# A change to a kernel

A Trainium2 kernel in Tile. Each change is traced through the code before it is run; then its result is given, and at the end why.

## The kernel

This version passes the check below. Parts that the changes do not touch are left out, as marked.

~~~python
import itertools
import math
from contextlib import ExitStack
import numpy as np
import concourse.bass as bass
import concourse.tile as tile
from concourse import mybir
# ... lines 8 to 13 stand in the diff
PSUM = bass.MemoryType.PSUM
P = 128
D = 256
T = 1024
NT = T // P
EPS = 1e-5
MASKED = 1e30
TOP = 3e38
NH, HD, DR = 16, 16, 32
NPAIR = NH // 2
KD = HD + DR
VW = HD + 1
SCALE = 1.0 / math.sqrt(HD + DR)
QS = -SCALE
LOW, HIGH = 1e-30, 1e10
TURN = 1e17
DEPTH, HEADS, DH, WINDOW = 2, 8, 64, 128
INNER = HEADS * DH
HID = int(D * 4 * 2 / 3)
HCH = [(i, min(P, HID - i)) for i in range(0, HID, P)]
NHC = len(HCH)
CH = 512
NCH = T // CH
class Evacuate:
    def __init__(self, nc, pattern):
        self.nc, self.pattern, self.n = nc, pattern, 0
    def __call__(self, out, in_):
# ... lines 41 to 44 left out
        else:
            self.nc.scalar.copy(out, in_)
# ... lines 47 to 74 left out
):
    nc = tc.nc
    B = x.shape[0]
    const = ctx.enter_context(tc.tile_pool(name="const", bufs=1))
    dram = ctx.enter_context(tc.tile_pool(name="dram", bufs=1, space=bass.MemoryType.DRAM))
    ident = const.tile([P, P], F32, name="ident")
    make_identity(nc, ident)
    half = const.tile([P, 16], F32, name="half")
    nc.gpsimd.memset(half, -0.5)
    x2d = [dram.tile([P, NT, D], F32, tag=f"x2d{b}", name=f"x2d{b}") for b in range(B)]
# ... lines 85 to 88 left out
    def norm_some(xt, n, dst, off, wide, tag, small, psum, evac, b):
# ... lines 90 to 95 left out
        nc.vector.tensor_scalar(ve, mv[:, :, 1], EPS, None, ALU.add)
        rstd = small.tile([P, n], F32, tag="rstd", name=f"rstd{b}")
        rsqrt(rstd, ve, n)
        for g in range(n // 4):
            xn = wide.tile([P, 4, D], F32, tag=tag, name=f"xn{b}_{g}")
            for i in range(4):
                t = 4 * g + i
                nc.vector.tensor_scalar(
                    xn[:, i, :], xt[:, t, :], mv[:, t, 0:1], rstd[:, t : t + 1], ALU.subtract, ALU.mult
                )
            for c in range(2):
                ps = psum.tile([P, 512], F32, tag="mm", name=f"psn{b}_{g}_{c}")
                for i in range(4):
                    nc.tensor.transpose(ps[:, i * P : (i + 1) * P], xn[:, i, c * P : (c + 1) * P], ident)
                evac(dst[:, c, off + g * 512 : off + (g + 1) * 512], ps)
    def mla(ctx: ExitStack, verdict):
        wp = ctx.enter_context(tc.tile_pool(name="w_mla", bufs=1))
        p1 = ctx.enter_context(tc.tile_pool(name="p1", bufs=1))
        even = ctx.enter_context(tc.tile_pool(name="even", bufs=1))
        xp = ctx.enter_context(tc.tile_pool(name="x_mla", bufs=3))
        odd = ctx.enter_context(tc.tile_pool(name="odd", bufs=1))
        late = ctx.enter_context(tc.tile_pool(name="late", bufs=1))
        small = ctx.enter_context(tc.tile_pool(name="small1", bufs=2))
# ... lines 119 to 121 left out
        psum = banks.enter_context(tc.tile_pool(name="psum1", bufs=2, space=PSUM))
        ctx.callback(banks.close)
        shared = None
        def two_banks(name):
            pool = pscore if shared is None else next(shared)
            return pool.tile([P, 2, 512], F32, tag="sc", name=name)
        def bank(name):
            if shared is None:
                return psum.tile([P, 512], F32, tag="mm", name=name)
            return two_banks(name)[:, 0, :]
        of = (even, odd)
        on_v, on_a = Evacuate(nc, "v"), Evacuate(nc, "a")
        HALF = [slice(n * 512, (n + 1) * 512) for n in range(2)]
        def load_x(b):
            xt = xp.tile([P, NT, D], F32, tag="x", name=f"x{b}")
# ... lines 137 to 142 left out
        QUARTER = [slice(32 * n, 32 * n + 32) for n in range(4)]
# ... lines 144 to 146 left out
        def flip(out, t):
            nc.tensor.transpose(out, t, ident)
        first = load_x(0)
        wkvd = wp.tile([P, 2, P], F32, name="wkvd")
        nc.scalar.dma_start(wkvd, W_kv_down.rearrange("(c p) d -> p c d", p=P))
        wqrope = wp.tile([P, 2, DR], F32, name="wqrope")
        wkrope = wp.tile([P, DR], F32, name="wkrope")
        nc.scalar.dma_start(wqrope, W_q_rope.rearrange("(c p) d -> p c d", p=P))
        nc.scalar.dma_start(wkrope, W_k_rope)
        tab = wp.tile([P, 2, T], F32, name="tab")
        nc.scalar.dma_start(tab, rope_tab)
        wqnat = wp.tile([P, 2, D], F32, name="wqnat")
        nc.sync.dma_start(wqnat, W_q.rearrange("(c p) d -> p c d", p=P))
        wknat = wp.tile([P, D], F32, name="wknat")
        nc.sync.dma_start(wknat, W_k_up)
        wv = wp.tile([P, D], F32, name="wv")
        nc.sync.dma_start(wv, W_v_up)
        wout = late.tile([P, 2, D], F32, name="wout")
        for e in range(2):
            for r in range(4):
                lo = 32 * r + HD * e
                nc.sync.dma_start(
                    wout[lo : lo + HD],
                    W_o.rearrange("(m e r p) d -> e r p m d", m=2, e=2, r=4)[e, r],
                )
        wqr = wp.tile([P, 2, P], F32, name="wqr")
        wkr = wp.tile([P, 1, P], F32, name="wkr")
        HR = DR // 2
        for dst, src, plain in ((wqr, wqrope, (1, 1, 0, 0)), (wkr, wkrope.unsqueeze(1), (1, 0, 1, 0))):
            for n, same in enumerate(plain):
# ... lines 177 to 198 stand in the diff
            nc.gpsimd.memset(t[:, :, : NH * VW].rearrange("p t (h d) -> p t h d", d=VW)[..., HD:], 1.0)
            nc.gpsimd.memset(t[:, :, NH * VW :], 1.0)
            vs.append(t)
        ers = [late.tile([P, 1280 + 2048 * c], F32, name=f"er{c}") for c in range(2)]
        most = wp.tile([P, B * 12], F32, name="most")
        least = wp.tile([P, B * 12], F32, name="least")
# ... lines 205 to 211 stand in the diff
                b = self.b
                if part == 0:
                    if n == 0:
                        self.found = []
                    self.mv = small.tile([P, 4, 2], F32, tag="mv", name=f"mv{b}_{n}")
                mv = self.mv
                st = small.tile([P, 2, 6], F32, tag="bnst", name=f"bnst{b}_{n}_{part}")
                for i in range(2):
                    nc.vector.bn_stats(st[:, i], self.x[:, 4 * n + 2 * part + i, :])
                for i in range(2):
                    nc.vector.bn_aggr(mv[:, 2 * part + i, :], st[:, i])
                if part == 0:
                    return
                ve = small.tile([P, 4], F32, tag="ve", name=f"ve{b}_{n}")
                nc.vector.tensor_scalar(ve, mv[:, :, 1], EPS, None, ALU.add)
                rstd = small.tile([P, 4], F32, tag="rstd", name=f"rstd{b}_{n}")
                rsqrt(rstd, ve, 4)
                self.found.append((mv, rstd))
            def normalise(self, n, part):
                mv, rstd = self.found[n]
                if part == 0:
                    if n == 0:
                        self.xn = []
                    self.xn.append(p1.tile([P, 4, D], F32, tag="xn", name=f"xn{self.b}_{n}", bufs=3))
                xn = self.xn[n]
                for i in (2 * part, 2 * part + 1):
                    nc.vector.tensor_scalar(
                        xn[:, i, :], self.x[:, 4 * n + i, :], mv[:, i, 0:1], rstd[:, i : i + 1],
                        ALU.subtract, ALU.mult,
                    )
            def turn(self, n, c):
                if n == c == 0:
                    self.xnT = p1.tile([P, 2, T], F32, tag="xnT", name=f"xnT{self.b}")
                    self.xnc = [self.xnT[:, 0, :], self.xnT[:, 1, :]]
                ps = bank(f"psn{self.b}_{n}_{c}")
                for i in range(4):
                    flip(ps[:, i * P : (i + 1) * P], self.xn[n][:, i, c * P : (c + 1) * P])
                on_a(self.xnT[:, c, HALF[n]], ps)
            def dense(self, name, ws, rhs, n, c, part):
                first, end = c == 0 and not part, c == len(ws) - 1 and part != 0
                if first:
                    self.sums[name, n] = bank(f"{name}{self.b}_{n}")
                ps = self.sums[name, n]
                cols = slice(0, 512) if part is None else slice(256 * part, 256 * part + 256)
                times(ps[:, cols], ws[c], rhs[c][:, HALF[n]][:, cols], first, end)
                return self.sums.pop((name, n)) if end else None
            def down(self, n, c, part=None):
                if n == c == 0 and not part:
                    self.ckvT = p1.tile([P, T], F32, tag="ckvT", name=f"ckvT{self.b}")
                ps = self.dense("psc", [wkvd[:, 0, :], wkvd[:, 1, :]], self.xnc, n, c, part)
                if ps is not None:
                    on_a(self.ckvT[:, HALF[n]], ps)
            def rope_q(self, n, c, part=None):
                if n == c == 0 and not part:
                    self.rq = p1.tile([P, T], F32, tag="rq", name=f"rq{self.b}")
                ps = self.dense("psrq", [wqr[:, 0, :], wqr[:, 1, :]], self.xnc, n, c, part)
                if ps is not None:
                    nc.vector.tensor_tensor(self.rq[:, HALF[n]], ps, tab[:, 0, HALF[n]], ALU.mult)
            def rope_k(self, n, part=None):
                if n == 0 and not part:
                    self.rk = p1.tile([P, T], F32, tag="rk", name=f"rk{self.b}")
# ... lines 273 to 296 stand in the diff
                    self.sums["psv"] = bank(f"psv{self.b}_{g}")
                ps = self.sums["psv"]
                for i in range(2) if part is None else (part,):
                    t = 2 * g + i
                    times(ps[:, i * D : (i + 1) * D], self.ckvT[:, t * P : (t + 1) * P], wv, True, True)
                if part == 0:
                    return
                on_a(
                    self.v[:, 2 * g : 2 * g + 2, : NH * VW].rearrange("p a (h d) -> p a h d", h=NH)[..., :HD],
                    ps.rearrange("p (a h d) -> p a h d", a=2, h=NH),
                )
            def block(self, c, kb):
                q0 = max(c * 512, kb * P)
                w = (c + 1) * 512 - q0
                at = 0
                for i in list(range(4 * c + 1)) + [4 * c + 1, 4 * c + 3, 4 * c + 2]:
                    if i == kb:
                        break
                    at += (c + 1) * 512 - max(c * 512, i * P)
                return q0, w, ers[c][:, at : at + w]
            def rotary(self, c, kb):
                q0, w, er = self.block(c, kb)
                ps = bank(f"psR{self.b}_{c}_{kb}")
                times(ps[:, :w], self.rk[:, kb * P : (kb + 1) * P], self.rq[:, q0 : q0 + w], True, True)
                n = 12 * self.b + 8 * (1 - c) + kb
                nc.scalar.activation(er, ps[:, :w], AF.Exp, scale=SCALE, accum_out=most[:, n : n + 1])
                nc.scalar.activation(ps[:, :w], ps[:, :w], AF.Exp, scale=-SCALE, accum_out=least[:, n : n + 1])
                if q0 == kb * P:
                    nc.gpsimd.affine_select(
                        out=er[:, :P], in_=er[:, :P], pattern=[[1, P]],
                        compare_op=ALU.is_ge, fill=0.0, base=0, channel_multiplier=-1,
                    )
            def start(self):
                b = self.b
                self.rs = small.tile([P, 2, 4, 16], F32, tag="rs", name=f"rs{b}")
                self.acc, self.onat, self.oTs, self.adds = {}, {}, {}, {}
            def scores(self, key, parts):
                two = [two_banks(f"sc{self.b}_{key}_{i}") for i in range(2)]
# ... lines 335 to 346 stand in the diff
                    pt = late.tile([P, 2, 512], F32, tag="pt", name=f"pt{self.b}_{key}_{i}", bufs=6)
                    nc.scalar.activation(pt, sc, AF.Exp, scale=SCALE)
                    pts.append(pt)
                return pts
            def turned(self, parts, pts):
                c, g, kb = parts[0]
                _, w, er = self.block(c, kb)
                if len(parts) == 2 and parts[1][1] == g:
                    er = ers[c][:, sum(512 for i in range(4 * c + 1)) :][:, :512]
                    w = 512
                er = er.unsqueeze(1)
                for pt in pts:
                    t = pt.rearrange("p j (s w) -> p (j s) w", w=w)
                    nc.vector.tensor_tensor(t, t, er.to_broadcast([P, 1024 // w, w]), ALU.mult)
            def values(self, parts, pts):
                lo, ended = 0, []
                for c, g, kb in parts:
                    q0, w, _ = self.block(c, kb)
                    if kb == 0:
                        self.acc[g] = pacc.tile([P, 512], F32, tag=f"acc{g % 2}", name=f"acc{self.b}_{c}_{g}")
                    for n in range(4):
                        h = 4 * g + n
                        nc.tensor.matmul(
                            self.acc[g][32 * n : 32 * n + 32, q0 - c * 512 :],
                            self.v[:, kb, h * VW : h * VW + 32], pts[n // 2][:, n % 2, lo : lo + w],
                            start=(kb == 0), stop=(kb == 4 * c + 3),
                        )
                    lo += w
                    if kb == 4 * c + 3:
                        oT = late.tile([P, 512], F32, tag="oaT", name=f"oaT{self.b}_{c}_{g}", bufs=2)
                        on_a(oT, self.acc.pop(g))
                        ended.append((c, g, oT))
                return ended
            def finished(self, c, g, oT):
                nat = late.tile([P, 16, 32], F32, tag="onat", name=f"onat{self.b}_{c}_{g}", bufs=3)
                nc.vector.transpose(nat.rearrange("p b d -> p (b d)"), oT)
                r = self.rs[:, c, g]
                nc.vector.reciprocal(r, nat[:, :, HD])
                e = g % 2
                if e == 0:
                    self.onat[c, g // 2] = nat
                nc.vector.tensor_tensor(
                    self.onat[c, g // 2][:, :, HD * e : HD * e + HD], nat[:, :, :HD],
                    r.unsqueeze(2).to_broadcast([P, 16, HD]), ALU.mult,
                )
            def turn_back(self, c, g):
                if g % 2:
                    t = late.tile([P, 512], F32, tag="oT", name=f"oT{self.b}_{c}_{g}", bufs=3)
                    nc.vector.transpose(t, self.onat.pop((c, g // 2)).rearrange("p b d -> p (b d)"))
                    self.oTs[c, g // 2] = t
                if (c, g) == (0, 3):
                    verdict(self.rs.rearrange("p c g b -> p (c g b)"), f"a{self.b}")
            def out_add(self, t, i, c=None):
                if i == 0 and not c:
                    self.adds[t] = bank(f"psx{self.b}_{t}").rearrange("p (i d) -> p i d", i=2)
                ps = self.adds[t]
                for n in range(2) if c is None else (c,):
                    col = (t + i) % 4 * P
                    times(ps[:, i], self.oTs[t // 4, n][:, col : col + P], wout[:, n, :], n == 0, n == 1)
                if i == 1 and c != 0:
                    del self.adds[t]
                    two = slice(t, t + 2)
                    nc.vector.tensor_tensor(self.x[:, two, :], ps, self.x[:, two, :], ALU.add)
                    nc.sync.dma_start(x2d[self.b][:, two], self.x[:, two, :])
        beside = {}
        def at(step, who, name, *args):
            beside.setdefault(step, []).append((who, name, args))
        for step, who, *what in (
            (0, -1, "out_add", 6, 1, 1), (0, 0, "query", 1, 1, 0),
            (1, 0, "query", 1, 1, 1),
            (2, 0, "value", 2),
            (3, 0, "keys", 1, 0), (3, 0, "keys", 1, 1, 0), (3, 1, "statistics", 1, 1),
            (4, 0, "keys", 1, 1, 1), (4, 0, "query", 0, 0, 0), (4, 1, "normalise", 0, 0),
            (5, 0, "query", 0, 0, 1), (5, 1, "normalise", 0, 1),
# ... lines 421 to 450 stand in the diff
        ):
            at(step, who, *what)
        batches = [Batch(b) for b in range(B)]
        def do(b, step, only=(-1, 0, 1, 2)):
            for who, name, args in beside.get(step, []):
                if who in only and 0 <= b + who < B:
                    act = getattr(batches[b + who], name)
                    if b == B - 1 and who == 0 and name.startswith("out"):
                        held.append((act, args))
                    else:
                        act(*args)
        units = []
        for c in (1, 0):
            for g in (0, 2):
                k0 = 4 * c
                units += [[(c, i, kb)] for kb in range(k0 + 1) for i in (g, g + 1)]
                units.append([(c, g, k0 + 2), (c, g + 1, k0 + 2)])
                units += [[(c, i, k0 + 1), (c, i, k0 + 3)] for i in (g, g + 1)]
        held = []
        for b in (-2, -1):
            for step in range(len(units)):
                do(b, step)
        ALONE = 1 + max(step for step, what in beside.items() for who, name, _ in what if who == 0 and not name.startswith("out"))
        E = mybir.EngineType
        line, done, turning = [], [], []
        with tc.manual_schedule(engines={E.PE, E.DVE, E.Activation, E.Pool}):
            for b in range(B + 1):
                for step in range(len(units) if b < B else 9):
# ... lines 479 to 482 left out
                    if b < B:
                        if step == 0:
                            batches[b].start()
                        line.append((batches[b], units[step], batches[b].scores(step, units[step])))
# ... lines 487 to 503 left out
                    if done:
                        bt, e = done.pop(0)
                        bt.finished(*e)
                        turning.append((bt, e[:2]))
# ... lines 508 to 511 left out
        verdict.add(ok.rearrange("p m n -> p (m n)"), "turn")
    ST = CH // P
# ... lines 514 to 516 left out
    def local(ctx: ExitStack, verdict):
        wa = ctx.enter_context(tc.tile_pool(name="w_att", bufs=1))
        small = ctx.enter_context(tc.tile_pool(name="small3", bufs=4))
        px = ctx.enter_context(tc.tile_pool(name="l_x", bufs=3))
        pxT = ctx.enter_context(tc.tile_pool(name="l_xT", bufs=2))
        p1 = ctx.enter_context(tc.tile_pool(name="l1", bufs=1))
        p2 = ctx.enter_context(tc.tile_pool(name="l2", bufs=2))
        ppair = [ctx.enter_context(tc.tile_pool(name="pair0", bufs=1, space=PSUM))]
        psum = ctx.enter_context(tc.tile_pool(name="psum3", bufs=3, space=PSUM))
        ppair.append(ctx.enter_context(tc.tile_pool(name="pair1", bufs=1, space=PSUM)))
        pacc = ctx.enter_context(tc.tile_pool(name="pacc3", bufs=1, space=PSUM))
        evac = Evacuate(nc, "a")
        ones = p1.tile([P, 32], F32, name="ones_l")
        nc.gpsimd.memset(ones, 1.0)
        rest_hid = p1.tile([P, CH // 2], F32, name="rest_hid")
        nc.gpsimd.memset(rest_hid, 0.0)
        for lo in (0, 64):
            nc.gpsimd.memset(rest_hid[lo + 32 : lo + 64], 1.0)
        stats = p1.tile([P, 2, B * DEPTH * NT], F32, name="stats")
        xs = [dram.tile([P, NT, D], F32, tag=f"xs{b}", name=f"xs{b}") for b in range(B)]
        ys = [dram.tile([T + 1, D], F32, tag=f"y{i}", name=f"y{i}") for i in range(3)]
# ... lines 538 to 561 left out
        def load_o(l):
            w = wa.tile([P, 4, D], F32, tag="o", name=f"l_o{l}")
# ... lines 564 to 571 left out
        def load_mlp(l):
# ... lines 573 to 575 left out
            w["2"] = wa.tile([P, NF + 1, D], F32, tag="2", name=f"l_2{l}")
# ... lines 577 to 593 left out
            for lo in (0, 64):
                nc.sync.dma_start(w["2"][lo : lo + REST, NF, :], w2[l, FULL:])
                nc.sync.dma_start(w["2"][lo + REST : lo + REST + 1, NF, :], b2[l].rearrange("(o e) -> o e", o=1))
            with nc.allow_non_contiguous_dma(reason="columns of biases, once"):
# ... lines 598 to 609 left out
        def load_x2(b, n):
            xt = p1.tile([P, ST, D], F32, tag="x2", name=f"x2_{b}_{n}")
            nc.sync.dma_start(xt, x2d[b][:, ST * n : ST * n + ST])
            return xt
        def statistics(t, key):
# ... lines 615 to 620 left out
            nc.vector.tensor_scalar(ve, mv[:, :, 1], EPS, None, ALU.add)
# ... lines 622 to 624 left out
        def normalise(t, found):
            mv, rstd = found
            for i in range(ST):
                nc.vector.tensor_scalar(
                    t[:, i, :], t[:, i, :], mv[:, i, 0:1], rstd[:, i : i + 1], ALU.subtract, ALU.mult
                )
        def squares(t, key, z):
            r = t.rearrange("p i (c x d) -> p x i c d", c=2, x=4)
            turned = p1.tile([P, 4, ST, 2, 32], F32, tag="turned", name=f"turned{key}")
# ... lines 634 to 640 left out
        def turn(dst, off, t, key, chunks=range(2)):
            for c in chunks:
                ps = psum.tile([P, CH], F32, tag="mm", name=f"pst{key}_{c}")
                for i in range(ST):
                    nc.tensor.transpose(ps[:, i * P : (i + 1) * P], t[:, i, c * P : (c + 1) * P], ident)
                evac(dst[:, c, off : off + CH], ps)
        def stream(b, l):
            xs_ = px.tile([P, NT, D], F32, tag="xs", name=f"xs{b}_{l}")
            parts = [slice(ST * n, ST * n + ST) for n in range(NCH)]
            for part in parts:
                nc.sync.dma_start(xs_[:, part], (xs if l else x2d)[b][:, part])
            yield
            if l == 0:
                found = [statistics(xs_[:, parts[0]], f"s{b}_0")]
            yield
            if l == 0:
                normalise(xs_[:, parts[0]], found[0])
                found.append(statistics(xs_[:, parts[1]], f"s{b}_1"))
            yield
            xT = pxT.tile([P, 2, T + 1], F32, tag="xT", name=f"xT{b}_{l}")
            nc.gpsimd.memset(xT[:, 1, 0:1], 0.0)
            for n in range(NCH):
                if l == 0 and n == ((l, b) == (0, 0)):
                    normalise(xs_[:, parts[1]], found[1])
                if (l, b) == (0, 0):
                    for c in range(2):
                        turn(xT, 1 + n * CH, xs_[:, parts[n]], f"s{b}_{l}_{n}", chunks=(c,))
# ... lines 668 to 672 left out
                for i in range(ST):
                    for c in range(2):
                        lo = 1 + n * CH + i * P
                        nc.sync.dma_start(
                            xT[:, c, lo : lo + P].rearrange("p (a t) -> p a t", t=32),
# ... lines 678 to 681 left out
        qkT = p1.tile([P, PLACES + 1, 4, 2, 4, 32], F32, name="qkT")
# ... lines 683 to 689 left out
        class Pass:
# ... lines 691 to 698 left out
            def qk(self, i):
# ... lines 700 to 708 left out
                sq = p1.tile([P, 2, HEADS, DH], F32, tag="sq", name=f"sq{key}")
                nc.scalar.activation(sq, qk, AF.Square)
                t1 = p1.tile([P, 2, HEADS, DH], F32, tag="t1", name=f"t1{key}", bufs=2)
                nc.vector.tensor_tensor(t1, qk, A[:, i].unsqueeze(2).to_broadcast([P, 2, HEADS, DH]), ALU.mult)
                t2 = p1.tile([P, 2, HEADS, DH], F32, tag="t2", name=f"t2{key}")
                for lo, hi in ((0, H), (H, 0)):
                    nc.vector.tensor_tensor(
                        t2[:, :, :, lo : lo + H], qk[:, :, :, hi : hi + H],
                        S[:, i, :, lo : lo + H].unsqueeze(2).to_broadcast([P, 2, HEADS, H]), ALU.mult,
                    )
                nc.gpsimd.tensor_tensor(t1, t1, t2, ALU.add)
                ss = small.tile([P, 2, HEADS], F32, tag="ss", name=f"ss{key}")
                nc.vector.tensor_reduce(ss, sq, AX.X, ALU.add)
# ... lines 722 to 726 left out
            def v(self, i):
# ... lines 728 to 733 left out
                self.vs[i] = p1.tile([P, INNER], F32, tag="v", name=f"v{key}", bufs=6)
                evac(self.vs[i], pv)
            def transposes(self, i):
                key = self.key(i)
                r = self.rot.pop(i).rearrange("p n h d -> p n (h d)").rearrange("p n (c x d) -> p n x c d", c=4, x=4)
                t = p1.tile([P, 4, 4, 2, 32], F32, tag="turned", name=f"turned{key}")
# ... lines 740 to 755 left out
            def scores(self, i):
# ... lines 757 to 760 left out
                for g in range(2):
                    key = f"{self.key(i)}_{g}"
                    flat = next(turns)
                    for c in range(2):
                        for j in range(2):
                            rows = slice(64 * j, 64 * j + DH)
                            for t in range(4):
                                keys = slice(32 * t, 32 * t + 32)
                                q0, q1 = 32 * t, min(32 * t + 32 + P, n * P)
                                nc.tensor.matmul(
                                    flat[keys, 2 * j + c, q0:q1].rearrange("p (b t) -> p b t", t=32),
                                    qkT[rows, at, t, 1, 2 * g + c, :],
                                    q[rows, q0 // 32 : q1 // 32, 0, 2 * g + c, :], start=True, stop=True,
                                )
                    pt = p1.tile([P, 4, 2 * P], F32, tag="pt", name=f"pt{key}", bufs=5)
                    nc.scalar.activation(pt[:, :, : n * P], flat[:, :, : n * P], AF.Exp, scale=-1.0)
# ... lines 777 to 785 left out
                    self.pts[i].append(pt)
            def both(self, i):
                self.sums = [self.pts[i][g][:, :, :P] for g in range(2)]
                if i:
                    for g in range(2):
                        t = p1.tile([P, 4, P], F32, tag="both", name=f"both{self.key(i)}_{g}", bufs=2)
                        nc.vector.tensor_tensor(t, self.sums[g], self.pts[i - 1][g][:, :, P:], ALU.add)
                        self.sums[g] = t
            def values(self, i):
                key, vs, pts, oTs = self.key(i), self.vs, self.pts, self.oTs
                blocks = [(i - 1, P)] if i else []
                blocks.append((i, 0))
# ... lines 798 to 811 left out
                for g in range(2):
                    for j in range(4):
                        nc.tensor.matmul(
                            s[32 * j : 32 * j + 32, g, :], ones, self.sums[g][:, place(j), :], start=True, stop=True
                        )
                rs = p1.tile([P, 2, P], F32, tag="lrs", name=f"rs{key}")
# ... lines 818 to 821 left out
                nc.vector.tensor_reduce(stats[:, 1, at : at + 1], s, AX.XY, ALU.add)
# ... lines 823 to 826 left out
                nc.vector.tensor_reduce(stats[:, 0, at : at + 1], rs, AX.XY, ALU.add)
                if i:
                    del vs[i - 1], pts[i - 1]
            def output(self, n):
                oT = self.oTs.pop(n)
                x_, y, key = self.x_, self.y, f"{self.b}_{self.l}"
                two = slice(2 * n, 2 * n + 2)
                ps = psum.tile([P, 2, D], F32, tag="mm", name=f"psw{key}_{n}")
# ... lines 835 to 840 left out
                nc.vector.tensor_tensor(x_[:, two], ps, x_[:, two], ALU.add)
                rows = slice(2 * n * P, (2 * n + 2) * P)
                nc.sync.dma_start(y[rows, :P].rearrange("(t p) d -> p t d", p=P), x_[:, two, :P])
                rows = slice(2 * n * P + 1, (2 * n + 2) * P + 1)
                nc.sync.dma_start(y[rows, P:].rearrange("(t p) d -> p t d", p=P), x_[:, two, P:])
                m, o = divmod(2 * n + 2, ST)
                if o == 0:
                    self.hs[m - 1] = p2.tile([P, ST, D], F32, tag="h", name=f"h{key}_{m - 1}")
                    rows = slice((m - 1) * CH, m * CH)
                    nc.sync.dma_start(self.hs[m - 1], y[rows].rearrange("(t p) d -> p t d", p=P))
# ... lines 851 to 854 left out
        def look_at_chunk(k):
            if k < len(chunks):
                n, m = chunks[k]
                found[k] = statistics(made[n].hs[m], f"h{made[n].key(m)}")
        def norm_chunk(k):
            if k < len(chunks):
                n, m = chunks[k]
                normalise(made[n].hs[m], found.pop(k))
# ... lines 863 to 870 left out
        def scale_chunk(k, w):
            if k in ON_PE:
# ... lines 873 to 875 left out
                for c in range(2):
                    ps = psum.tile([P, CH], F32, tag="mm", name=f"psth{k}_{c}")
                    for i in range(ST):
                        nc.tensor.transpose(ps[:, i * P : (i + 1) * P], t[:, i, c * P : (c + 1) * P], ident)
                    nc.scalar.activation(
                        d[:, c], ps, AF.Identity, scale=w["gain"][:, c : c + 1], bias=w["shift"][:, c : c + 1]
                    )
                ds[k] = d.rearrange("p c (s a t) -> p c s a t", a=4, t=32)
            elif k < len(chunks):
                for c in range(2):
                    nc.scalar.activation(
                        ds[k][:, :, c], ds[k][:, :, c], AF.Identity, scale=w["gain"][:, c : c + 1],
# ... lines 888 to 890 left out
        def mlp():
# ... lines 892 to 899 left out
            for k, (q, n) in enumerate(chunks):
# ... lines 901 to 912 left out
                hid = p1.tile([P, NF, CH], F32, tag="hid", name=f"hid{key}")
                for i in range(NF):
# ... lines 915 to 918 left out
                    nc.vector.scalar_tensor_tensor(
                        hid[:, i, :], a, w["b1"][:, 2 * i : 2 * i + 1], ge, ALU.add, ALU.mult
# ... lines 921 to 926 left out
                last = slice(2 * NF, 2 * NF + 1)
# ... lines 928 to 930 left out
                for g in range(2):
                    cols = slice(CH // 2 * g, CH // 2 * (g + 1))
                    nc.vector.scalar_tensor_tensor(
                        rest_hid[64 * g : 64 * g + REST], both[:REST, cols], w["b1"][:REST, last],
                        ge[:REST, cols], ALU.add, ALU.mult,
# ... lines 936 to 941 left out
                sums = [psum.tile([P, 2, D], F32, tag="mm", name=f"psy{key}_{g}") for g in range(2)]
                for g, ps in enumerate(sums):
                    for t in range(2):
                        cols = slice((2 * g + t) * P, (2 * g + t + 1) * P)
                        for i in range(NF):
                            nc.tensor.matmul(
                                ps[:, t, :], hid[:, i, cols], w["2"][:, i, :], start=(t == i == 0), stop=False
                            )
                for t in range(2):
                    for g, ps in enumerate(sums):
                        rows = slice(64 * g, 64 * g + 64)
                        nc.tensor.matmul(
                            ps[:, t, :], rest_hid[rows, t * P : (t + 1) * P], w["2"][rows, NF, :], start=False,
                            stop=(t == 1),
                        )
                for g, ps in enumerate(sums):
                    part = slice(ST * n + 2 * g, ST * n + 2 * g + 2)
                    nc.vector.tensor_tensor(x_[:, part], ps, x_[:, part], ALU.add)
                    if l + 1 < DEPTH:
                        nc.sync.dma_start(xs[b][:, part], x_[:, part])
                    else:
                        rows = slice(n * CH + 2 * g * P, n * CH + (2 * g + 2) * P)
                        both = xt[:, 2 * g : 2 * g + 2]
                        nc.vector.tensor_tensor(both, x_[:, part], both, ALU.add)
                        nc.sync.dma_start(out[b, rows].rearrange("(t p) d -> p t d", p=P), both)
# ... lines 967 to 982 left out
        for _ in range(3 + 2 * NCH):
# ... lines 984 to 994 left out
        with tc.manual_schedule(engines={E.PE, E.DVE, E.Activation, E.Pool}):
            for step in range(windows + LAG):
# ... lines 997 to 1004 left out
                late = step < windows and n and i == 0 and b == 0
                each(step, "both", 4)
                if not late:
                    each(step, "qk", 0)
                each(step, "transposes", 1)
                if not late:
# ... lines 1011 to 1024 left out
                if late:
# ... lines 1026 to 1034 left out
        ok = p1.tile([P, 2, B * DEPTH * NT], F32, name="okl")
        for m, top in enumerate((HIGH, 1 / LOW)):
            nc.vector.tensor_scalar(ok[:, m, :], stats[:, m, :], top, None, ALU.is_le)
        verdict.add(ok.rearrange("p m n -> p (m n)"), "local")
    def general_mla(ctx: ExitStack):
        wp = ctx.enter_context(tc.tile_pool(name="w_mla", bufs=1))
        xp = ctx.enter_context(tc.tile_pool(name="x_mla", bufs=2))
        p1 = ctx.enter_context(tc.tile_pool(name="p1", bufs=1))
        p2 = ctx.enter_context(tc.tile_pool(name="p2", bufs=2))
        small = ctx.enter_context(tc.tile_pool(name="small1", bufs=4))
        psum = ctx.enter_context(tc.tile_pool(name="psum1", bufs=3, space=PSUM))
        evac = Evacuate(nc, "va")
        def load_x(b):
            xt = xp.tile([P, NT, D], F32, tag="x", name=f"x{b}")
# ... lines 1049 to 1055 left out
        wkvd = wp.tile([P, 2, P], F32, name="wkvd")
        nc.sync.dma_start(wkvd, W_kv_down.rearrange("(c p) d -> p c d", p=P))
        wqa = wp.tile([P, 2, P], F32, name="wqa")
        wqb = wp.tile([P, 2, P], F32, name="wqb")
        wka = wp.tile([P, P], F32, name="wka")
        wkb = wp.tile([P, P], F32, name="wkb")
        wq = wp.tile([P, 2, NPAIR, P], F32, name="wq")
        wk = wp.tile([P, NPAIR, P], F32, name="wk")
        for t in (wqa, wqb, wka, wkb, wq, wk):
            nc.gpsimd.memset(t, 0.0)
        HR = DR // 2
        with nc.allow_non_contiguous_dma(reason="weights, once"):
            for c in range(2):
                rows = slice(c * P, (c + 1) * P)
                for j in range(2):
                    o = j * 64 + HD
                    nc.sync.dma_start(wqa[:, c, o : o + DR], W_q_rope[rows, :])
                    nc.sync.dma_start(wqb[:, c, o : o + HR], W_q_rope[rows, HR:])
                    nc.sync.dma_start(wqb[:, c, o + HR : o + DR], W_q_rope[rows, :HR])
            for j in range(2):
                o = j * 64 + HD
# ... lines 1077 to 1079 left out
            for c in range(2):
                nc.sync.dma_start(
                    wq[:, c].rearrange("p n (j s) -> p (n j) s", j=2)[:, :, :HD],
                    W_q[c * P : (c + 1) * P, :].rearrange("p (h d) -> p h d", d=HD),
                )
            nc.sync.dma_start(
                wk.rearrange("p n (j s) -> p (n j) s", j=2)[:, :, :HD],
                W_k_up.rearrange("p (h d) -> p h d", d=HD),
            )
        cosT = wp.tile([P, T], F32, name="cosT")
        nc.sync.dma_start(cosT, rope_cos)
        sinT = wp.tile([P, T], F32, name="sinT")
        nc.sync.dma_start(sinT, rope_sin)
        wv = wp.tile([P, D], F32, name="wv")
        nc.sync.dma_start(wv, W_v_up)
        wout = wp.tile([P, 2, D], F32, name="wout")
        nc.sync.dma_start(wout, W_o.rearrange("(c p) d -> p c d", p=P))
        mask = wp.tile([P, T], F32, name="mask")
        nc.gpsimd.memset(mask, 0.0)
        nc.gpsimd.affine_select(
            out=mask[:, T - P :], in_=mask[:, T - P :], pattern=[[-1, P]], compare_op=ALU.is_ge,
            fill=MASKED, base=0, channel_multiplier=1,
        )
        def rope(dst, wa, wb, rhs, scale, name):
            k = len(rhs)
            for n in range(2):
                cols = slice(n * 512, (n + 1) * 512)
                parts = []
                for w, tab, s in ((wa, cosT, "a"), (wb, sinT, "b")):
                    ps = psum.tile([P, 512], F32, tag="mm", name=f"ps{name}{s}{n}")
                    for c in range(k):
                        nc.tensor.matmul(ps, w[c], rhs[c][:, cols], start=(c == 0), stop=(c == k - 1))
                    r = p2.tile([P, 512], F32, tag=f"rope{s}", name=f"r{name}{s}{n}", bufs=1)
                    nc.vector.scalar_tensor_tensor(r, ps, scale, tab[:, cols], ALU.mult, ALU.mult)
                    parts.append(r)
                nc.gpsimd.tensor_tensor(dst[:, cols], parts[0], parts[1], ALU.add)
        for b in range(B):
            xnT = p2.tile([P, 2, T], F32, tag="xnT", name=f"xnT{b}")
            norm_transposed(xt, xnT, 0, p2, "xn", small, psum, evac, f"a{b}")
            ckvT = p2.tile([P, T], F32, tag="ckvT", name=f"ckvT{b}")
            for n in range(2):
                cols = slice(n * 512, (n + 1) * 512)
# ... lines 1122 to 1140 left out
            onat = p1.tile([P, NT, D], F32, tag="onat", name=f"onat{b}")
            for pr in range(NPAIR):
                qp = p2.tile([P, T], F32, tag="qp", name=f"qp{b}_{pr}")
                kp = p2.tile([P, T], F32, tag="kp", name=f"kp{b}_{pr}")
                for n in range(2):
                    cols = slice(n * 512, (n + 1) * 512)
# ... lines 1147 to 1156 left out
                sums = small.tile([P, NT, 2], F32, tag="sums", name=f"sums{b}_{pr}")
                for qt in range(NT):
                    nk = (qt + 1) * P
                    scs = []
                    for j in range(2):
                        rows = slice(64 * j, 64 * j + KD)
# ... lines 1163 to 1264 left out
    def general_local(ctx: ExitStack):
        p1 = ctx.enter_context(tc.tile_pool(name="f1", bufs=1))
        p2 = ctx.enter_context(tc.tile_pool(name="f2", bufs=2))
        p3 = ctx.enter_context(tc.tile_pool(name="f3", bufs=3))
        small = ctx.enter_context(tc.tile_pool(name="small2", bufs=4))
        psum = ctx.enter_context(tc.tile_pool(name="psum2", bufs=3, space=PSUM))
        evac = Evacuate(nc, "va")
        mask = p1.tile([P, 2, WINDOW], F32, name="mask2")
# ... lines 1273 to 1293 left out
        def window(l, b, w, xT, before):
# ... lines 1295 to 1345 left out
            sums = small.tile([P, HEADS], F32, tag="wsums", name=f"sums{key}")
            for g in range(2):
                sc = psum.tile([P, 4, 2, WINDOW], F32, tag="big", name=f"sc{key}_{g}", bufs=2)
                pt = p2.tile([P, 4, 2, WINDOW], F32, tag="p", name=f"p{key}_{g}")
                for i in range(4):
                    h = 4 * g + i
                    rows = slice(64 * (h % 2), 64 * (h % 2) + DH)
# ... lines 1353 to 1384 left out
        def attention(l, b, xT):
            xA = stream(f"xA{b}_{l}")
            kv = None
            for n in range(NCH):
# ... lines 1389 to 1395 left out
                cols = slice(1 + n * CH, 1 + (n + 1) * CH)
# ... lines 1397 to 1405 left out
        def mlp(l, b, xA):
            xM = stream(f"xM{b}_{l}")
            w = W[l]
            for n in range(NCH):
# ... lines 1410 to 1454 left out
                cols = slice(1 + n * CH, 1 + (n + 1) * CH)
# ... lines 1456 to 1493 left out
    class Verdict:
        def __init__(self):
            self.n = 0
        def add(self, ok, name):
# ... lines 1498 to 1515 left out
    with tc.tile_pool(name="psum_v", bufs=1, space=PSUM) as psum:
        ps = psum.tile([1, 1], F32, name="psbad")
        nc.tensor.matmul(ps, bad, column, start=True, stop=True)
        nc.vector.tensor_copy(count, ps)
    taken = nc.values_load(count[0:1, 0:1], min_val=0, max_val=P)
    with tc.If(taken > 0):
        with ExitStack() as one:
            general_mla(one)
        with ExitStack() as weights:
# ... lines 1525 to 1527 left out
            with tc.tile_pool(name="rawtables", bufs=1) as tmp:
# ... lines 1529 to 1531 left out
def _tables():
# ... lines 1533 to 1546 left out
    scale = base[None, :] ** ((t.astype(np.float64) - T // 2) / (WINDOW // 2))[:, None]
# ... lines 1548 to 1562 left out
def _build(inputs):
# ... lines 1564 to 1566 left out
    for name, a in [(n, inputs[n]) for n in _INS] + list(_tables().items()):
        a = np.ascontiguousarray(a)
        arrays[f"in_{name}_dram"] = a
        args.append(
            nc.dram_tensor(f"in_{name}_dram", a.shape, mybir.dt.from_np(a.dtype), kind="ExternalInput").ap()
        )
    shape = arrays["in_L0_attn_x_dram"].shape
    args.append(nc.dram_tensor("out_0_dram", shape, F32, kind="ExternalOutput").ap())
# ... lines 1575 to 1582 left out
~~~

## The check

Each version is built for the chip and then run in the instruction-level simulator with its race detector on. The run must end, and the outputs must be finite and agree with the reference within bounds. A version can fail by a data race, a semaphore race, a deadlock, NaN or inf, wrong values, a read of memory that it has not written, or a refusal by the build. The simulator fills memory that was never written with NaN and refuses most reads of bytes that still belong to an earlier tile. Tile gives a tile its slot at its first write; tiles of one tag take their slots in the order in which the code first writes them, while other ready work may be reordered; a deadlock over slots is found when the kernel is built. The race detector takes semaphore waits and drains, with what follows from them, as order. Queue order serves between TensorE's matmuls and transposes, except in the row-tile case below; on another engine it does not order a compute instruction's write after an earlier compute instruction's read, whatever the distance. It also counts as data races, when nothing orders them, two engines on one PSUM bank and 32-partition quadrant, reads included; two matmuls from different row tiles of one tiling mode into one bank and quadrant; and two Pool instructions in which different Q7 cores both read or both write the same 16 partitions, the cores being counted from each operand's start partition. A wait on an engine's compute instruction covers its earlier compute instructions. Most reads of SBUF or PSUM bytes last written under another tensor's name are refused, padding included.

## Change 1, to the kernel above

~~~diff
--- before.py
+++ after.py
@@ -8,6 +8,7 @@
 from concourse._compat import with_exitstack
 from concourse.masks import make_identity
 F32 = mybir.dt.float32
+F32R = mybir.dt.float32r
 AF = mybir.ActivationFunctionType
 ALU = mybir.AluOpType
 AX = mybir.AxisListType
@@ -177,22 +178,6 @@
                 for a in range(2):
                     lo = (a if same else 1 - a) * HR
                     nc.scalar.copy(dst[:, :, n * DR + a * HR : n * DR + a * HR + HR], src[:, :, lo : lo + HR])
-        wq = wp.tile([P, 2, 2, 4, 2, HD], F32, name="wq")
-        wk = wp.tile([P, 2, 4, 2, HD], F32, name="wk")
-        mask = wp.tile([P, 2], F32, name="mask")
-        for e in range(2):
-            nc.vector.tensor_reduce(
-                mask[:, e : e + 1], ident.rearrange("p (r e d) -> p r e d", e=2, d=HD)[:, :, e, :], AX.XY, ALU.add
-            )
-        for m in range(2):
-            for e in range(2):
-                cols = slice(128 * m + 64 * e, 128 * m + 64 * e + 64)
-                nc.scalar.copy(
-                    wq[:, :, m, :, e, :], wqnat[:, :, cols].rearrange("p c (r d) -> p c r d", d=HD)
-                )
-                nc.scalar.copy(wk[:, m, :, e, :], wknat[:, cols].rearrange("p (r d) -> p r d", d=HD))
-        wq = wq.rearrange("p c m r e d -> p c m (r e d)")
-        wk = wk.rearrange("p m r e d -> p m (r e d)")
         vs = []
         for i in range(2):
             t = of[i].tile([P, NT, NH * VW + 32 - VW], F32, name=f"v{i}")
@@ -205,7 +190,7 @@
         class Batch:
             def __init__(self, b):
                 self.b = b
-                self.sums = {}
+                self.sums, self.q, self.k = {}, {}, {}
             def load(self):
                 self.x = load_x(self.b) if self.b else first
             def statistics(self, n, part):
@@ -273,24 +258,40 @@
                 ps = self.dense("psrk", [wkr[:, 0, :]], [self.ckvT], n, 0, part)
                 if ps is not None:
                     nc.vector.tensor_tensor(self.rk[:, HALF[n]], ps, tab[:, 1, HALF[n]], ALU.mult)
+            def halves(self, ps, name):
+                t = p1.tile([P, 2, 512], F32R, tag="halves", name=f"{name}{self.b}", bufs=2)
+                on_a(t[:, 0], ps)
+                nc.vector.tensor_tensor(t[:, 1], ps, t[:, 0], ALU.subtract)
+                return t.bitcast(F32)
             def query(self, m, n, c, part=None):
-                if m == 0 and n == 1 and c == 0 and not part:
-                    self.q = of[self.b % 2].tile([P, 2, T], F32, tag="q", name=f"q{self.b}")
-                ps = self.dense(f"psq{m}_", [wq[:, 0, m, :], wq[:, 1, m, :]], self.xnc, n, c, part)
-                if ps is not None:
-                    on_a(self.q[:, m, HALF[n]], ps)
+                w = [wqnat[:, i, m * P : (m + 1) * P] for i in range(2)]
+                ps = self.dense(f"psq{m}_", w, self.xnc, n, c, part)
+                if ps is None:
+                    return
+                t = self.halves(ps, f"qh{m}{n}_")
+                for g in (2 * m, 2 * m + 1):
+                    q = of[g % 2].tile([P, 2, 512], F32, tag="q", name=f"q{self.b}_{g}_{n}", bufs=3)
+                    for s in range(2):
+                        nc.sync.dma_start(
+                            q.rearrange("(n s p) h f -> n s p h f", n=4, s=2)[:, s],
+                            t[64 * (g % 2) : 64 * (g % 2) + 64].rearrange("(n p) h f -> n p h f", n=4),
+                        )
+                    self.q[g, n] = q.bitcast(F32R)
             def keys(self, m, n, part=None):
-                if n == 0 and not part:
-                    if m == 0:
-                        self.k = []
-                    for e in range(2):
-                        g = 2 * m + e
-                        self.k.append(of[self.b % 2].tile([P, T], F32, tag=f"k{g}", name=f"k{self.b}_{g}"))
-                ps = self.dense(f"psk{m}_", [wk[:, m, :]], [self.ckvT], n, 0, part)
-                for e in range(2) if ps is not None else ():
-                    nc.scalar.activation(
-                        self.k[2 * m + e][:, HALF[n]], ps, AF.Identity, scale=mask[:, e : e + 1]
-                    )
+                ps = self.dense(f"psk{m}_", [wknat[:, m * P : (m + 1) * P]], [self.ckvT], n, 0, part)
+                if ps is None:
+                    return
+                t = self.halves(ps, f"kh{m}{n}_")
+                for g in (2 * m, 2 * m + 1):
+                    k = of[self.b % 2 if (m, n) == (0, 0) else 0].tile(
+                        [P, 512], F32, tag=f"k{g}{n}", name=f"k{self.b}_{g}_{n}"
+                    )
+                    for s in range(2):
+                        nc.sync.dma_start(
+                            k.rearrange("(n s p) f -> n s p f", n=4, s=2)[:, s],
+                            t[64 * (g % 2) : 64 * (g % 2) + 64, s].rearrange("(n p) f -> n p f", n=4),
+                        )
+                    self.k[g, n] = k.bitcast(F32R)
             def value(self, g, part=None):
                 self.v = vs[self.b % 2]
                 if not part:
@@ -335,12 +336,15 @@
                 lo = 0
                 for c, g, kb in parts:
                     q0, w, _ = self.block(c, kb)
-                    for n in range(4):
-                        rows = slice(32 * n, 32 * n + 32)
-                        nc.tensor.matmul(
-                            two[n // 2][:, n % 2, lo : lo + w], self.k[g][rows, kb * P : (kb + 1) * P],
-                            self.q[rows, g // 2, q0 : q0 + w], start=True, stop=True,
-                        )
+                    k = self.k[g, kb // 4][:, kb % 4 * P : (kb % 4 + 1) * P]
+                    q = self.q[g, c][:, :, q0 - c * 512 :]
+                    for h in (1, 0):
+                        for n in range(4):
+                            rows = slice(32 * n, 32 * n + 32)
+                            nc.tensor.matmul(
+                                two[n // 2][:, n % 2, lo : lo + w], k[rows], q[rows, h],
+                                start=(h == 1), stop=(h == 0),
+                            )
                     lo += w
                 pts = []
                 for i, sc in enumerate(two):
@@ -421,30 +425,30 @@
             (6, -1, "out_add", 0, 0), (6, 1, "normalise", 1, 0),
             (7, -1, "out_add", 0, 1), (7, -1, "out_add", 2, 0, 0),
             (8, -1, "out_add", 2, 0, 1), (8, -1, "out_add", 2, 1),
-            (9, 0, "value", 3), (9, 0, "query", 1, 0, 0, 0),
-            (10, 0, "query", 1, 0, 0, 1), (10, 0, "query", 1, 0, 1), (10, 1, "normalise", 1, 1),
+            (9, 0, "value", 3), (9, 0, "rotary", 0, 3),
+            (10, 0, "rotary", 0, 1), (10, 1, "normalise", 1, 1),
             (11, 0, "rotary", 0, 0), (11, 1, "turn", 0, 0),
             (12, 0, "rotary", 0, 2), (12, 1, "down", 0, 0, 0), (12, 1, "turn", 0, 1),
             (13, 1, "down", 0, 0, 1), (13, 1, "down", 0, 1),
-            (14, 0, "rotary", 0, 1),
-            (15, 0, "rotary", 0, 3), (15, 1, "turn", 1, 0),
+            (14, 0, "query", 1, 0, 0),
+            (15, 0, "query", 1, 0, 1), (15, 1, "turn", 1, 0),
             (16, 1, "down", 1, 0), (16, 1, "turn", 1, 1),
             (17, 1, "down", 1, 1), (17, 1, "rope_q", 0, 0, 0),
             (18, 1, "rope_q", 0, 0, 1), (18, 1, "rope_q", 0, 1),
             (19, 1, "rope_q", 1, 0), (19, 1, "rope_k", 0, 0),
             (20, 1, "rope_k", 0, 1), (20, 1, "rope_q", 1, 1), (20, 2, "load"),
-            (21, 1, "rope_k", 1), (21, 1, "query", 0, 1, 0, 0),
-            (22, 1, "query", 0, 1, 0, 1), (22, 1, "query", 0, 1, 1),
-            (23, 1, "keys", 0, 0), (23, 2, "statistics", 0, 0),
+            (21, 1, "rope_k", 1),
+            (22, 1, "keys", 0, 0),
+            (23, 1, "keys", 0, 1), (23, 2, "statistics", 0, 0),
             (24, 1, "value", 0),
             (25, 1, "value", 1),
-            (26, 1, "keys", 0, 1), (26, 2, "statistics", 0, 1),
-            (27, 1, "rotary", 1, 0),
-            (28, 1, "rotary", 1, 1),
-            (29, 1, "rotary", 1, 2), (29, 1, "rotary", 1, 7),
-            (30, 1, "rotary", 1, 3),
+            (26, 1, "query", 0, 1, 0), (26, 2, "statistics", 0, 1),
+            (27, 1, "query", 0, 1, 1), (27, 1, "rotary", 1, 7),
+            (28, 1, "rotary", 1, 0),
+            (29, 1, "rotary", 1, 1),
+            (30, 1, "rotary", 1, 2),
             (31, 1, "rotary", 1, 6), (31, 0, "out_add", 4, 0),
-            (32, 0, "out_add", 4, 1),
+            (32, 1, "rotary", 1, 3), (32, 0, "out_add", 4, 1),
             (33, 1, "rotary", 1, 4),
             (34, 1, "rotary", 1, 5), (34, 2, "statistics", 1, 0),
             (35, 0, "out_add", 6, 0), (35, 0, "out_add", 6, 1, 0),
~~~

### Trace

1. Hunks in order.
   - Hunk 1 names `F32R`.
   - Hunk 2 drops `wq`, `wk`, `mask` and the copies filling them.
   - Hunk 3 adds dictionaries `self.q`, `self.k`.
   - Hunk 4 adds `halves` (tag `halves`, `bufs=2`, pool `p1`). `query` and `keys` take weights from `wqnat`, `wknat` and move results by DMA into tags `q` (3 slots in each of `even`, `odd`) and `k{g}{n}`.
   - Hunk 5 makes each score two accumulating F32R matmuls.
   - Hunk 6 moves `query`, `keys` and `rotary` calls between steps.

2. Space. Removed per partition: `wq` 2 KiB, `wk` 1 KiB, `q` 2 x 8 KiB, `k` 2 x 16 KiB, in all 51 KiB. Added: `halves` 2 x 4 KiB; `q` 2 pools x 3 x 4 KiB = 24 KiB; `k` 8 x 2 KiB in `even` and 2 x 2 KiB in `odd` = 20 KiB, in all 52 KiB. Growth is about 1 KiB, and the total cannot be formed from the printed lines.

3. Does the head layout survive? Group g = 2m+e held columns 128m + 64e + 16r. Now `psq` row 64e + 16n + p is column 128m + 64e + 16n + p of `W_q`, the same head. The `q` rows 32n + 16s + p take that row for both s; the `k` rows take half s. A K=32 matmul at half h gives (k0 + k1)·q_h, and h = 1, 0 together give the full product. The arithmetic is sound.

4. PSUM in `scores`. Row tile n writes `two[n // 2][:, n % 2]`, one bank per n, so no two row tiles share a bank. `start=(h == 1)` opens and `stop=(h == 0)` closes. In a two-part unit the second part's start clears bits only after the first part's pair has ended, and its columns are disjoint. Closed by the bank index `[n // 2][:, n % 2]`.

5. `halves`: ACT copies `ps` to `t[:, 0]`; VectorE reads `ps` and `t[:, 0]`. The read of `t[:, 0]` orders the engines, so both are not on the bank at once. VectorE has one PSUM and one SBUF input, which is legal. The `bitcast(F32)` keeps both DMA sides one dtype, so the SP queue does no cast.

6. The DMA destination `q.rearrange("(n s p) h f -> n s p h f", ...)[:, s]` has n stepping 32 partitions and p stepping one. The Trainium skill's DMA page says a non-leading dim stepping whole partitions on the SBUF side mis-addresses on silicon. How the builder lowers this view or the simulator treats it is not shown, so the point stays an open risk. Whether the builder accepts F32R matmul operands that a DMA wrote as F32 is also open.

7. Unit numbering. For c=1, each g pair has 5·2 + 1 + 2 = 13 units: steps 0-12 and 13-25. For c=0, each pair has 1·2 + 1 + 2 = 5: steps 26-30 and 31-35.

8. `q` slots, even pool. First writes run (m0,n1) at step 27 of the previous batch, (m1,n1) at step 1, (m0,n0) at step 5, (m1,n0) at step 15. The fourth takes the slot of (m0,n1), last read at unit 12, before 15. The next batch's (m0,n1) at step 27 takes (m1,n1), last read at unit 25. These three slots suffice.

9. `k` slots. `k01` and `k11` serve c=1, g 0 and 1, up to unit 12, and are rewritten at step 23. `k00` and `k10` live to unit 30, but the next batch writes them at step 22 in the other pool through `of[self.b % 2 ...]`. Tags for g 2, 3 live to unit 35 and are rewritten at steps 3 and 4. That lifetime closes.

10. `rotary` order. `rotary 1, 7` of the next batch moves from step 29 to 27, while unit 25 uses the kb 7 block of `ers[1]`. The lag of `turned` is in left-out lines, so this cannot be settled here. For c=0, steps 9-12 precede the first use at unit 26.

11. What do the moved queries read? `query` passes `self.xnc`, views of `self.xnT`, made in `turn` by `p1.tile([P, 2, T], F32, tag="xnT", ...)`. Pool `p1` has `bufs=1` and the call names no `bufs`, so all batches share one slot.

12. Before the change, the last reader of batch b's `xnT` was `(10, 0, "query", 1, 0, 1)`. The next batch's first write is `(11, 1, "turn", 0, 0)`, an ACT evacuation into `self.xnT[:, c, HALF[n]]`. Order 10 then 11 fitted one slot. Now the readers are `(14, 0, "query", 1, 0, 0)` and `(15, 0, "query", 1, 0, 1)`, after that write.

13. Run b = 0, with batch 1 behind it.
   - Step 11: PE transposes batch 1 into a bank, and ACT must copy it to batch 1's `xnT`. That first write needs the slot, whose release depends on all accessors of batch 0's `xnT`, including PE matmuls from steps 14 and 15.
   - Step 12: PE has `down 0, 0, 0` for batch 1, whose operand is `self.xnc[0]`, the tile ACT cannot yet write. PE stops there, before steps 14 and 15.
   - The cycle is: ACT evacuation at 11 waits for PE matmuls at 14 and 15; these stand behind PE `down` at 12; `down` waits for the evacuation at 11.

14. Could reordering break the cycle? Both parts lie inside `tc.manual_schedule(engines={E.PE, E.DVE, E.Activation, E.Pool})`, so PE and ACT keep code order. Even apart from `down`, the ACT exponentials of units 12 and on stand behind the blocked evacuation. The `only` argument of `do` can split a step, but the printed step numbers are three apart. The batch count is not printed as a number; `who` offsets up to 2 and double tiles by `b % 2` imply at least two batches.

15. Other readers: `keys 1, *` at steps 3-4 and `value 3` at 9 precede `down 0, 0` at 12, which first-writes the next `ckvT` by 13. `rotary 0, *` by step 12 precedes `rope_q` at 17. Only `xnT` is crossed.

16. Weighing: the `xnT` cycle is certain on the fixed order once two batches exist, and slot deadlocks are found at build. The DMA partition view and F32R rules are possible faults resting on unseen behaviour. The forecast is a deadlock over the single `xnT` slot.

Verdict before the run: it deadlocks (chance of passing: 4 in 100).

### Result

The version deadlocked.

~~~text
DeadlockException: Deadlock detected!
Tile x3_2561 (needed by I-2562, InstDMACopy from kernel.py::139) is waiting for a slot of tag 'x' of pool 'x_mla' (bufs=3); all of that tag's slots are held by x0_107, x1_287, x2_1153.
Tile xnT1_825 (needed by I-831, InstTensorCopy from kernel.py::47) is waiting for a slot of tag 'xnT' of pool 'p1' (bufs=1); all of that tag's slots are held by xnT0_201.
If the tiles on a line above must be live at the same time, raise bufs= for their tag or give some of them another tag.
  line 1584, in kernel: nc, arrays = _build(inputs)
  line 1579, in _build: with tile.TileContext(nc) as tc:
~~~

## Trying a fix

Steps 12 and 13 found this: xnT1_825, needed by I-831, waits on the one slot held by xnT0_201, because query 1, 0 moved to steps 14 and 15. x3_2561 likely only stalls behind that cycle. Both halves must precede step 11 again; rotary 0 can swap back.

~~~diff
--- before.py
+++ after.py
@@ -426,11 +426,11 @@
             (7, -1, "out_add", 0, 1), (7, -1, "out_add", 2, 0, 0),
             (8, -1, "out_add", 2, 0, 1), (8, -1, "out_add", 2, 1),
-            (9, 0, "value", 3), (9, 0, "rotary", 0, 3),
-            (10, 0, "rotary", 0, 1), (10, 1, "normalise", 1, 1),
+            (9, 0, "value", 3), (9, 0, "query", 1, 0, 0, 0),
+            (10, 0, "query", 1, 0, 0, 1), (10, 0, "query", 1, 0, 1), (10, 1, "normalise", 1, 1),
             (11, 0, "rotary", 0, 0), (11, 1, "turn", 0, 0),
             (12, 0, "rotary", 0, 2), (12, 1, "down", 0, 0, 0), (12, 1, "turn", 0, 1),
             (13, 1, "down", 0, 0, 1), (13, 1, "down", 0, 1),
-            (14, 0, "query", 1, 0, 0),
-            (15, 0, "query", 1, 0, 1), (15, 1, "turn", 1, 0),
+            (14, 0, "rotary", 0, 1),
+            (15, 0, "rotary", 0, 3), (15, 1, "turn", 1, 0),
             (16, 1, "down", 1, 0), (16, 1, "turn", 1, 1),
             (17, 1, "down", 1, 1), (17, 1, "rope_q", 0, 0, 0),
~~~

The last reader of `xnT` comes at step 10, before the next batch's write at 11. The fourth `q` tile now asks at step 10 for a slot read until unit 12, but only its DMA waits, and no compute before unit 31 needs it. `halves` is next taken at step 22. Space is unchanged. Hidden risks remain: `rotary 1, 7` at step 27 against a lag in left-out lines, the DMA partition views and the F32R operands. Chance of passing: 66 in 100.

The patched version was refused by the build.

~~~text
ValueError: I-305: the build refuses the DMA traced at kernel.py:290. Dim 1 of its source access pattern on kh00_0_301, [[16384, 4], [1024, 16], [1, 512]] ([step, count] in elements), steps 1 partition, but only dim 0's step may select partitions of SB. Step partitions in dim 0 only: reorder the other side of the copy instead, or issue one DMA for each step of dim 1.
  line 1585, in kernel: r = run(nc, [arrays], core_ids=[0])
~~~

### A second try, on top of the first

The first fault is gone: the deadlock no longer shows, and one it hid does. I-305 copies `kh00_0_301`, the `halves` tile of `keys`. `rearrange("(n p) f -> n p f", n=4)` gives steps 16384 and 1024; a row holds 2 x 512 = 1024 elements, so dim 1 walks 16 partitions. Step 6 left this open. The destination has the same form, n stepping 32 partitions and p one, so reordering the other side cannot serve: each side needs its blocks of 16 rows. `query` makes the same views on both sides and would be refused next. A repair must leave partitions to dim 0 alone; one DMA for each n and s does so: rows 64·(g % 2) + 16n of the source to 32n + 16s of the destination.

~~~diff
--- before.py
+++ after.py
@@ -273,8 +273,7 @@
                     q = of[g % 2].tile([P, 2, 512], F32, tag="q", name=f"q{self.b}_{g}_{n}", bufs=3)
                     for s in range(2):
-                        nc.sync.dma_start(
-                            q.rearrange("(n s p) h f -> n s p h f", n=4, s=2)[:, s],
-                            t[64 * (g % 2) : 64 * (g % 2) + 64].rearrange("(n p) h f -> n p h f", n=4),
-                        )
+                        for r in range(4):
+                            to, lo = 32 * r + HD * s, 64 * (g % 2) + HD * r
+                            nc.sync.dma_start(q[to : to + HD], t[lo : lo + HD])
                     self.q[g, n] = q.bitcast(F32R)
             def keys(self, m, n, part=None):
@@ -288,8 +287,7 @@
                     )
                     for s in range(2):
-                        nc.sync.dma_start(
-                            k.rearrange("(n s p) f -> n s p f", n=4, s=2)[:, s],
-                            t[64 * (g % 2) : 64 * (g % 2) + 64, s].rearrange("(n p) f -> n p f", n=4),
-                        )
+                        for r in range(4):
+                            to, lo = 32 * r + HD * s, 64 * (g % 2) + HD * r
+                            nc.sync.dma_start(k[to : to + HD], t[lo : lo + HD, s])
                     self.k[g, n] = k.bitcast(F32R)
             def value(self, g, part=None):
~~~

Each DMA now moves 16 consecutive partitions on both sides, so dim 0 alone selects them. For each group, 2 x 4 blocks of 16 fill all 128 rows exactly once, with the same head layout as step 3. Every call issues 16 DMAs in place of 4; space and tile lifetimes stay. What may still fail is the F32R operands written by DMA as F32, and `rotary 1, 7` at step 27 against the unseen lag of `turned`. Chance of passing: 66 in 100.

The patched version passed the check.

The first try ended the deadlock; the patched version passed, so its copies and F32R operands satisfy the check, though it was not run on a chip. It cures both faults and gives up the later place of `query 1, 0`. No run shows that swapping the `rotary 0` calls back was needed, and none refused the copies of `query` themselves: I-305 stopped the build at `kh00_0_301`, a tile of `keys`. Nor does any run show that both halves had to precede step 11: the cycle of step 13 needs them to stand behind `down` at step 12. In the second try, only a `query` or `keys` call that ends its sum issues the 16 copies; the other calls return before them.

## Why change 1 failed

Two rules decide. A bufs=1 tag admits its next tile only after the last reader of the previous one, and under `manual_schedule` PE and ACT cannot step round an instruction that needs the new tile. The printed code and the first message give this. Before the change, the last reading query at step 10 stood ahead of the next batch's `turn` at step 11.

The second fault came from the same change and was hidden by the first: only dim 0 of an SBUF-side DMA access pattern may select partitions. The second message and the Trainium skill's DMA page give this; splitting 64 rows as `(n p)` puts n in dim 0 and leaves p as a later dim that steps partitions. Before the change, `query` and `keys` wrote their tiles with ScalarE and issued no such copies, while the printed loop for `wout` already loaded blocks of `HD` rows, one DMA each. One DMA for each block of 16 rows removes that dim on both sides.

On a chip. The build stops while the instructions are being ordered, so no program exists and nothing reaches a chip.

The trace in hindsight. The forecast of a deadlock was right, and by the real cause: step 13 decided it, with steps 11 and 12 supplying the slot and the moved readers. It did not foresee that a second fault stood behind it. Step 6 came near, naming the partition view but weighing only the destination in `query` as a risk; the build refused a source in `keys`.

Step 9 is false in part: "Tags for g 2, 3 live to unit 35". `k20` and `k30` are last read at units 34 and 35, but `k21` and `k31` serve only c = 1, since `kb // 4` is 0 for c = 0, so they are last read at units 24 and 25. The lifetimes close all the same.

Step 8 is one unit late for the even pool: group 0 is last read for c = 1 at unit 11 and group 2 at unit 24, since units 12 and 25 belong to groups 1 and 3, which lie in the odd pool. Its conclusion stands.

Step 14 inferred at least two batches; the tile `x3_2561` shows at least four. It also rested on the left-out lines around `do`.

The patched version settles three doubts for the check: the space of step 2 suffices, the F32R operands that this kernel's copies from `halves` write by DMA as F32 are accepted (step 6), and `rotary 1, 7` at step 27 gives no fault against the unseen lag (step 10).

To carry over. When calls are moved in a hand-ordered pipeline, compare each moved reader's step with the first write that needs its tile's slot again, which with bufs=1 is the first write of the next tile of the tag; under a fixed engine order, a reader that stands on its engine behind an instruction needing that new tile deadlocks the build. Then check each new SBUF-side DMA view: only dim 0 may step partitions.
